# A change to a kernel

A Trainium2 kernel in raw Bass. Each change is traced through the code before it is run; then its result is given, and at the end why.

## The inputs

From the reference program:

~~~python
kernel_name = 'mk_perceiver_d1_seqx_r8_071ef0'
~~~

The reference program's inputs, by name, type and shape:

~~~text
x: float32 [16, 64, 256]
ctx_2048: float32 [16, 1601, 256]
mask_BxSxS2_ff0: float32 [16, 64, 1601]
L0_xattn_wq: float32 [256, 256]
L0_xattn_bq: float32 [256]
L0_xattn_wk: float32 [256, 256]
L0_xattn_bk: float32 [256]
L0_xattn_wv: float32 [256, 256]
L0_xattn_bv: float32 [256]
L0_xattn_wo: float32 [256, 256]
L0_xattn_bo: float32 [256]
L0_attn_W_Q: float32 [16, 256, 16]
L0_attn_W_K: float32 [16, 256, 16]
L0_attn_W_V: float32 [16, 256, 16]
L0_attn_W_G: float32 [256, 256]
L0_attn_W_O: float32 [256, 256]
L0_attn_gn_weight: float32 [256]
L0_attn_gn_bias: float32 [256]
L0_ffn_gate_w: float32 [16, 256]
L0_ffn_w_gate: float32 [16, 256, 176]
L0_ffn_w_up: float32 [16, 256, 176]
L0_ffn_w_down: float32 [16, 176, 256]
L0_ffn_sw_gate: float32 [256, 352]
L0_ffn_sw_up: float32 [256, 352]
L0_ffn_sw_down: float32 [352, 256]
~~~

## The kernel

This version passes the check below. Parts that the changes do not touch are left out, as marked.

~~~python
from contextlib import ExitStack
import concourse.bass as bass
from concourse import mybir
from concourse.alu_op_type import AluOpType as ALU
F32 = mybir.dt.float32
BF16 = mybir.dt.bfloat16
F32R = mybir.dt.float32r
ACT = mybir.ActivationFunctionType
AX = mybir.AxisListType
P = 128
B, N, C = 16, 64, 256
L = 1601
H, D = 16, 16
KC = C // P
HH = H // KC
TILES = B * N // P
PAIRS = H // 2
LT = -(-L // P)
LAST = L - (LT - 1) * P
NC4 = 4
# ... lines 21 to 24 left out
CM = CH[:-1] + [LM - CO[-1]]
E, I, TOPK = 16, 176, 4
IS = 2 * I
MT = E * I // P
ST = -(-IS // P)
JT = MT + ST
LANES = 4
ROUND = 12582912.0
BIG = 3.0e38
LN_EPS, Q_EPS, GN_EPS = 1e-5, 1e-8, 1e-5
def perceiver_program(nc, x, ctx_t, mask, wq, wk_t, wv_t, wo, bq, bo_b, bv_b, w_qkvg, w_o, gnw_b, gnb_b,
                      gate_t, w_gu, w_dn, ident, half_sel, group_sel, fold_sel, cos_t, sin_t, decay, expand, bk, out):
    with ExitStack() as ctx:
        def sem(name):
            return ctx.enter_context(nc.semaphore(name))
        def sb(stack, name, shape, dt=F32):
            return stack.enter_context(nc.sbuf_tensor(name, shape, dt))
        events = {}
        def ev(name):
            if name not in events:
                events[name] = sem(name)
            return events[name]
        def need(e, name, t):
            e.wait_ge(ev(name), t + 1)
        def hold(e):
            e.nop(nofuse=True)
        bank_s = [ctx.enter_context(nc.psum_tensor(f"scores{n}", [P, 512], F32)) for n in range(3)]
        bank_t = [ctx.enter_context(nc.psum_tensor(f"turned{n}", [P, 512], F32)) for n in range(2)]
        bank_x = ctx.enter_context(nc.psum_tensor("kv_proj", [P, 512], F32))
        bank_c = ctx.enter_context(nc.psum_tensor("chain", [P, 512], F32))
        bank_o = ctx.enter_context(nc.psum_tensor("attn_out", [P, 512], F32))
        ident_f = sb(ctx, "ident_f", [P, P])
        ident_b = sb(ctx, "ident_b", [P, P], BF16)
        o_all = sb(ctx, "o_all", [P, TILES, C])
        qt_all = sb(ctx, "qt_all", [P, KC, TILES * P])
        wo_qt = sb(ctx, "wo_qt", [P, KC, C], BF16)
        swo_b = sb(ctx, "swo_b", [P, C])
        half = sb(ctx, "half", [P, HH])
# ... lines 63 to 75 stand in the diff
            bks = sb(ph, "bks", [P, KC])
            s_wkv, s_wsp = sem("wkv_loaded"), sem("wkv_split")
            s_raw = [sem(f"ctx_loaded{n}") for n in range(2)]
            s_hi, s_split = sem("ctx_high"), sem("ctx_split")
            s_mk = [sem(f"mask_loaded{s}") for s in range(2)]
            s_k, s_v = sem("k_item_done"), sem("v_item_done")
            s_khi, s_klo, s_vo = sem("keys_high"), sem("keys_low"), sem("values_out")
            s_sc = sem("scores_done")
            s_ttr = sem("scores_masked")
            s_nm = sem("neg_max_ready")
            s_exp = sem("exp_done")
            s_t = sem("turned")
            s_ta, s_td = sem("turned_out_act"), sem("turned_out_dve")
            s_pv = sem("pv_done")
            s_oc = sem("attn_out_copied")
            s_om, s_ot = sem("attn_out_masked"), sem("attn_out_heads")
            s_otk, s_rc, s_tok = sem("attn_tokens"), sem("sums_inverted"), sem("attn_tokens_out")
            s_qm, s_qh, s_qb = sem("queries_masked_done"), sem("queries_high"), sem("queries_set")
            LASTI = TILES - 1
            SLOTS = 2 * PAIRS
            VN = -(-LT // 2)
            VC = [-(-min((c + 1) * CT, LT) // 2) if c < NC4 - 1 else VN for c in range(NC4)]
            def after(e, s, n):
                if not (isinstance(n, int) and n <= 0):
                    e.wait_ge(s, n)
            def load(sp, b, c):
                if not (isinstance(b, int) and b == 0 and c < 2):
                    sp.wait_ge(s_split, 4 * b + c - 1)
                sp.dma_start(raw[c % 2][:, :, 0:CM[c]],
                             ctx_t[b].rearrange("(k p) l -> p k l", p=P)[:, :, CO[c]:CO[c] + CM[c]]).then_inc(s_raw[c % 2], 16)
            def load_mask(sp, b, s):
                for j in range(2):
                    sp.dma_start(mk[s][j * N:(j + 1) * N, :], mask[b]).then_inc(s_mk[s], 16)
            def split(pool, b, c):
                n = 4 * b + c
                pool.wait_ge(s_raw[c % 2], 16 * (2 * b + c // 2 + 1))
                if not (isinstance(b, int) and b == 0):
                    pool.wait_ge(s_k, 8 * b - 3 + c)
                    pool.wait_ge(s_v, VN * b - VN + VC[c])
# ... lines 115 to 117 left out
                pool.tensor_tensor(cx[c][:, 1], raw[c % 2][:, :, 0:CM[c]], cx[c][:, 0].bitcast(F32),
                                   ALU.subtract).then_inc(s_split, 1)
# ... lines 120 to 168 left out
            with ExitStack() as first:
# ... lines 170 to 184 left out
                def lane_sb(name, shape, dt=F32):
                    return [sb(first, f"{name}{a}", shape, dt) for a in lanes]
# ... lines 187 to 245 left out
                    def link(ins):
                        done[0] += 1
                        ins.then_inc(s_wdve, 1)
                        dve.wait_ge(s_wdve, done[0])
# ... lines 250 to 274 left out
                        def each(instruction, after=None, name=None):
                            for a in lanes:
                                if n[0]:
                                    dve.wait_ge(s_link[a], LINKS * r + n[0])
                                if after:
                                    need(dve, after, LANES * r + a)
                                hold(dve)
                                instruction(a).then_inc(ev(name) if name else s_link[a], 1)
                            if not name:
                                n[0] += 1
# ... lines 285 to 320 left out
                def _(pe):
                    pe.wait_ge(ev("w_int_ready"), 1)
                    for m in range(2):
# ... lines 324 to 327 left out
                        mm.then_inc(ev("w_turned"), 1)
# ... lines 329 to 333 left out
                    with pe.Fori(0, TILES // LANES) as r:
                        for a in lanes:
# ... lines 336 to 340 left out
                            mm.then_inc(ev("q_int_turned"), 1)
                        for a in lanes:
                            need(pe, "q_xit_ready", LANES * r + a)
                            for k in range(KC):
                                mm = pe.matmul(bank_q[a][:, 0:C], xit[a][:, k, :], wq_qt[:, k, :],
                                               start=(k == 0), stop=(k == KC - 1))
                            mm.then_inc(ev("q_proj_done"), 1)
                        for a in lanes:
                            need(pe, "q_tok_ready", LANES * r + a)
                            for j in range(KC):
                                mm = pe.transpose(bank_q[a][:, j * P:(j + 1) * P], qtok[a][:, j * P:(j + 1) * P], ident_f[:, :])
                            mm.then_inc(ev("q_turned"), 1)
                        need(pe, "q_set", LANES * r + LANES - 1)
                    pe.wait_ge(s_wsp, 2)
                    for n in range(8):
# ... lines 356 to 358 left out
                        if n < VN:
                            if n:
                                pe.wait_ge(s_vo, n)
# ... lines 362 to 366 left out
            sums = [sb(ph, f"sums{s}", [P, PAIRS]) for s in range(2)]
            rtok = sb(ph, "rtok", [P, 2, PAIRS])
            oc = [sb(ph, f"out_copied{m}", [P, 4, 2, N]) for m in range(KC)]
            om = sb(ph, "out_masked", [P, 4, 2, N])
# ... lines 371 to 387 stand in the diff
                    pool.wait_ge(s_oc, 4 * hs + 4)
                    after(pool, s_ot, hs)
                    hold(pool)
                    pool.tensor_tensor(om[:, :, :, :], oc[m][:, :, :, :],
                                       group[:, :].unsqueeze(1).unsqueeze(3).to_broadcast([P, 4, 2, N]),
                                       ALU.mult).then_inc(s_om, 1)
                    pool.wait_ge(s_om, hs + 1)
                    hold(pool)
                    pool.tensor_tensor(ot[s][:, 4 * m:4 * m + 4, :], om[:, :, 0, :], om[:, :, 1, :], ALU.add).then_inc(s_ot, 1)
                def tile(i, first, last):
                    for h in range(4):
                        hs, s, m = 4 * i + h, h // 2, h % 2
# ... lines 400 to 405 stand in the diff
                            for c in range(NC4):
# ... lines 407 to 417 stand in the diff
                    hs, m, s = 4 * i + h, h % 2, (h // 2) % 2
                    if m == 0 and c == 0:
                        pe.wait_ge(s_qb, 2 * i + h // 2 + 1)
                    pe.wait_ge(s_klo, 4 * hs + c + 1)
                    cols = slice(CO[c], CO[c] + CM[c])
                    for k, (z, keys_part) in enumerate(((0, kh), (1, kh), (0, kl))):
                        for j in range(4):
# ... lines 425 to 427 left out
                            mm = pe.matmul(bank_4[j][:, 0:CM[c]], qb[s][r, m, z].rearrange("p h n -> p (h n)"),
                                           keys_part[r, m, cols], start=(k == 0), stop=(k == 2))
                            if k == 2:
                                mm.then_inc(s_sc, 1)
                def turn(i, u, g):
                    n = SLOTS * i + u
                    if g == 0:
                        pe.wait_ge(s_exp, n + 1)
                        after(pe, s_ta, 3 * n - 1)
                    elif g == 1:
                        after(pe, s_ta, 3 * n)
                    elif g == 2:
                        pe.wait_ge(s_ta, 3 * n + 1)
                    else:
                        pe.wait_ge(s_td, n + 1)
                    for q, lt in enumerate(range(4 * g, min(4 * g + 4, LT))):
                        rows = LAST if lt == LT - 1 else P
                        mm = pe.transpose(bank_t[g % 2][0:rows, q * P:(q + 1) * P],
                                          sm[(u // 4) % 2][u % 4][:, lt * P:lt * P + rows], ident_f[:, :])
                    mm.then_inc(s_t, 1)
                def pv(n, u, b, project):
# ... lines 449 to 451 left out
                    if u % PAIRS == 0:
                        pe.wait_ge(s_vo, VN * b + VN)
                    if project:
                        pe.wait_ge(s_klo, 10 + n)
                    else:
                        pe.wait_ge(s_oc, n - 1)
                        if u == PAIRS - 1:
                            pe.wait_ge(s_vo, VN * B)
                        elif u == PAIRS + 4:
                            pe.wait_ge(s_tok, B - 1)
                    bank = bank_v[(u + 1) % 2]
                    for lt in range(LT):
                        rows = LAST if lt == LT - 1 else P
                        z = lt % 4
                        mm = pe.matmul(bank[32 * z:32 * z + 32, 0:P], vt[s][0:rows, lt, m * P + 32 * j:m * P + 32 * j + 32],
                                       pt[u % 2][0:rows, lt, :], start=(lt < 4), stop=(lt >= LT - 4), skip_group_check=True)
                    mm.then_inc(s_pv, 1)
                def tokens(b, s, bank):
# ... lines 470 to 474 left out
                    for h in range(2):
                        mm = pe.matmul(bank[r, C + PAIRS * h:C + PAIRS * (h + 1)], ident_f[:, h * N:(h + 1) * N], sums[s][:, :],
                                       start=True, stop=True)
                    mm.then_inc(s_otk, 1)
                def tile(i, first, last):
                    for u in range(SLOTS):
                        n = SLOTS * i + u
                        h, j = u // 4, u % 4
                        b = 2 * i + u // PAIRS
                        project = not (last and h >= 2)
                        valued = u % PAIRS > 0 and not (last and u >= PAIRS)
                        turn(i, u, 0)
                        turn(i, u, 1)
                        if project:
                            if u % PAIRS == 1:
                                after(pe, s_oc, n - 2)
                            else:
# ... lines 492 to 497 stand in the diff
                                pe.wait_ge(s_klo, 9)
                            after(pe, s_oc, n - 1)
                            values(pe, u % PAIRS - 1, bank_v[(u + 1) % 2])
                        turn(i, u, 2)
                        turn(i, u, 3)
                        if u % PAIRS == 4 and not (first and u == 4):
                            if valued:
                                pe.wait_ge(s_vo, VN * (b + 1) + u % PAIRS)
# ... lines 506 to 511 stand in the diff
                        if not (first and u == 0):
                            pv(n - 1, u - 1 if u else SLOTS - 1, 2 * i + (u - 1) // PAIRS, project)
                for c in range(NC4):
                    scores(0, 0, c)
                scores(0, 1, 0)
                tile(0, True, False)
                with pe.Fori(1, LASTI) as i:
                    tile(i, False, False)
                tile(LASTI, False, True)
# ... lines 521 to 526 stand in the diff
                    ii, uu = (i, u) if u < SLOTS else (i + 1, u - SLOTS)
                    h, j = uu // 4, uu % 4
                    s, m = h // 2, h % 2
                    act.wait_ge(s_nm, 4 * ii + h + 1)
# ... lines 531 to 533 left out
                def turned_out(i, u, g):
# ... lines 535 to 539 left out
                    act.activation(pt[u % 2][0:rows, 4 * g:4 * g + k, :],
                                   bank_t[g % 2][0:rows, 0:k * P].rearrange("p (t n) -> p t n", t=k), ACT.Copy).then_inc(s_ta, 1)
                def out_copied(n, u):
                    m, j = (u // 4) % 2, u % 4
                    act.wait_ge(s_pv, n + 1)
                    act.activation(oc[m][:, j, :, :].rearrange("p h n -> p (h n)"), bank_v[(u + 1) % 2][:, 0:P],
                                   ACT.Copy).then_inc(s_oc, 1)
                def tile(i, first, last):
                    for u in range(SLOTS):
                        n = SLOTS * i + u
                        h, j = u // 4, u % 4
                        b = 2 * i + u // PAIRS
                        project = not (last and h >= 2)
                        valued = u % PAIRS > 0 and not (last and u >= PAIRS)
                        if not (first and u < 2):
                            uo = (u - 2) % SLOTS
                            if uo % 4 == 0:
                                after(act, s_om, 4 * i + (u - 2) // 4 - 1)
                            out_copied(n - 2, uo)
                        early = j != 3 and not (last and u + 1 >= SLOTS)
                        late = j == 3 and not (last and u + 1 >= SLOTS)
                        if early:
                            exp(i, u + 1)
                        turned_out(i, u, 0)
                        if late:
                            exp(i, u + 1)
                        if project:
                            keys_high(act, 4 * (h % 2) + j, 9 + n, bank_v[u % 2])
                        if valued:
# ... lines 569 to 574 stand in the diff
                    tile(i, False, False)
# ... lines 576 to 581 stand in the diff
                    hs, m, s = 4 * i + h, h % 2, (h // 2) % 2
                    if c == 0 and m == 0:
                        dve.wait_ge(s_mk[s], 32 * (i + h // 4) + 32)
                        hold(dve)
                    for j in range(4):
# ... lines 587 to 590 left out
                        dve.tensor_tensor_reduce(
                            out=sm[m][j][:, CO[c]:CO[c] + CH[c]], in0=bank_4[j][:, 0:CH[c]],
                            in1=mk[s][:, CO[c]:CO[c] + CH[c]], scale=-1.0, scalar=BIG, op0=ALU.add, op1=ALU.min,
                            accum_out=nmax[:, m, j, c:c + 1]).then_inc(s_ttr, 1)
                    if c == NC4 - 1:
                        dve.wait_ge(s_ttr, 16 * hs + 16)
                        after(dve, s_exp, 4 * hs - 4)
                        hold(dve)
                        dve.tensor_reduce(nmin[:, m, :], nmax[:, m, :, :], AX.X, ALU.min).then_inc(s_nm, 1)
# ... lines 600 to 605 left out
                def tokens_out(b, t, s, bank):
                    r = slice(s * N, (s + 1) * N)
                    dve.wait_ge(s_otk, b + 1)
                    dve.reciprocal(rtok[r, :, :].rearrange("p h a -> p (h a)"), bank[r, C:C + 2 * PAIRS]).then_inc(s_rc, 1)
                    dve.wait_ge(s_rc, b + 1)
                    hold(dve)
                    dve.tensor_tensor(o_all[r, bass.ds(t, 1), :].rearrange("p t (a h d) -> p (t a) h d", a=PAIRS, d=D),
                                      bank[r, 0:C].rearrange("p (a h d) -> p a h d", a=PAIRS, d=D),
                                      rtok[r, :, :].rearrange("p h a -> p a h").unsqueeze(3)
                                      .to_broadcast([N, PAIRS, 2, D]), ALU.mult).then_inc(s_tok, 1)
                def tile(i, first, last):
                    for u in range(SLOTS):
                        n = SLOTS * i + u
                        h, j = u // 4, u % 4
                        turned_out(i, u)
                        if not (last and h >= 2):
                            keys_low(dve, 4 * (h % 2) + j, 9 + n, bank_v[u % 2])
                        if u % PAIRS == 4 and not (first and u == 4):
                            b = 2 * i + u // PAIRS - 1
                            tokens_out(b, i if u > PAIRS else i - 1, 1 - u // PAIRS, bank_v[(u + 1) % 2])
# ... lines 626 to 631 stand in the diff
                tile(0, True, False)
                with dve.Fori(1, LASTI) as i:
# ... lines 634 to 645 stand in the diff
        comb = sb(keep, "comb", [3 * E, TILES * P], BF16)
        wex = sb(keep, "expand", [3 * E, MT, P], BF16)
        mx = sb(keep, "route_max", [P, TILES])
        es = sb(keep, "route_exp", [P, TILES, E])
# ... lines 650 to 660 left out
        s_wex, s_wl = sem("expand_loaded"), [sem(f"expert_w{n}") for n in range(2)]
        s_guh, s_gu, s_dh, s_dp = sem("wgu_high"), sem("wgu_split"), sem("wdn_high"), sem("wdn_split")
        s_ud, s_dn = sem("up_mm"), sem("down_done")
        def load_weights(sp, j, b):
            if not (isinstance(j, int) and j < 2):
                sp.wait_ge(s_dp, j - 1)
            sp.dma_start(wgu[b][:, :, :, :], w_gu[j]).then_inc(s_wl[b], 16)
            sp.dma_start(wdn[b][:, :], w_dn[j]).then_inc(s_wl[b], 16)
        def split_weights(pool, j, b, r):
# ... lines 670 to 676 left out
            pool.tensor_tensor(wgu_p[b][:, 1], wgu[b][:, :, :, :], wgu_p[b][:, 0].bitcast(F32), ALU.subtract).then_inc(s_gu, 1)
# ... lines 678 to 682 left out
            pool.tensor_tensor(wdn_p[b][:, 1], wdn[b][:, :], wdn_p[b][:, 0].bitcast(F32), ALU.subtract).then_inc(s_dp, 1)
        with ExitStack() as ph:
            lanes = range(TILES)
            def lane_sb(name, shape, dt=F32, n=TILES):
                return [sb(ph, f"{name}{a}", shape, dt) for a in range(n)]
            def flat(ap):
                return ap.rearrange("p h d -> p (h d)")
            def halves(ap):
# ... lines 691 to 719 stand in the diff
            ht, x3s = rqt, rkt
            rqb = lane_sb("ret_q_blocks", [P, KC, 2, HH, N], n=2)
            ret = lane_sb("ret_scores", [P, KC, HH * N], n=2)
            gs = lane_sb("gate", [P, C])
            sc = lane_sb("o_scales", [P, 4])
            stats = lane_sb("ln_stats", [P, 6])
            mv = lane_sb("ln_mean_var", [P, 2])
            rstd = lane_sb("ln_rstd", [P, 2])
# ... lines 728 to 747 stand in the diff
            def spread_heads(e, a, m, s):
                q = rqt[a][:, m, s * N:(s + 1) * N].unsqueeze(1).to_broadcast([P, HH, N])
                return e.tensor_tensor(rqb[a % 2][:, m, s], q, half[:, :].unsqueeze(2).to_broadcast([P, HH, N]), ALU.mult)
            @blk.gpsimd
            def _(pool):
                def root(name, on, dst, src, eps):
                    for a in on:
                        need(pool, name, a)
                        hold(pool)
                        pool.tensor_scalar(src(a), src(a), eps, None, ALU.add).then_inc(ev(name + "_eps"), 1)
# ... lines 758 to 768 stand in the diff
                    pool.tensor_tensor(gs[a][:, :], gs[a][:, :], gnw[:, :], ALU.mult).then_inc(ev("gate_wb"), 1)
                def spread_lane(a):
                    need(pool, "rq_ready", a)
                    if a >= 2:
# ... lines 773 to 778 left out
                for k in range(1, TILES + 2):
                    if k + 1 < TILES:
                        spread_lane(k + 1)
                    if k >= 2:
                        root("gn", [k - 2], lambda a: gst[a][:, 2, :], lambda a: gst[a][:, 1, :], GN_EPS)
                root("ln3", lanes, lambda a: rstd[a][:, 1:2], lambda a: mv[a][:, 1:2], LN_EPS)
                for j in range(2):
# ... lines 786 to 792 stand in the diff
                        if n[a]:
                            dve.wait_ge(s_step[a], n[a])
                        if after:
                            need(dve, after, a)
                        instruction(a).then_inc(ev(name) if name else s_step[a], 1)
                        if not name:
# ... lines 799 to 822 stand in the diff
                    zs, zo = slice(8 * z, 8 * z + 8), slice(8 - 8 * z, 16 - 8 * z)
                    return dve.tensor_tensor(rb[a][:, :, zs].rearrange("p (a h) d -> p a h d", a=2), qk(a)[:, :, :, zo],
                                             sint[:, :, zs].unsqueeze(2).to_broadcast([P, 2, H, D // 2]), ALU.mult)
                for one in range(0, TILES, 2):
                    on = [one, one + 1]
                    each(lambda a: dve.tensor_tensor(ra[a][:, :, :].rearrange("p (a h) d -> p a h d", a=2), qk(a),
                                                     cost[:, :, :].unsqueeze(2).to_broadcast([P, 2, H, D]), ALU.mult),
                         after="qk_done", on=on)
# ... lines 831 to 837 left out
                def head_stats(a):
                    on = [a]
                    each(lambda a: dve.tensor_reduce(gst[a][:, 0, :], heads(bank_a[a][:, 0:C]), AX.X, ALU.add),
                         after="yr_done", on=on)
# ... lines 842 to 865 left out
                each(lambda a: dve.tensor_tensor(yc[a][:, :, :], yc[a][:, :, :], by_head(gst[a][:, 2, :]), ALU.mult),
                     after="gn_root")
                each(lambda a: dve.tensor_tensor(flat(yc[a][:, :, :]), flat(yc[a][:, :, :]), gs[a][:, :], ALU.mult),
                     after="gate_wb")
                each(lambda a: dve.tensor_tensor(flat(yc[a][:, :, :]), flat(yc[a][:, :, :]), gb[a][:, :], ALU.add),
                     name="h_ready")
                each(lambda a: dve.tensor_tensor(o_all[:, a, :], o_all[:, a, :], bank_a[a][:, 0:C], ALU.add),
                     after="wo_done")
                norm(lambda a: o_all[:, a, :], "ln3", 1, "xn3_ready")
                for a in lanes:
                    need(dve, "x3h_ready", a)
                    dve.tensor_tensor(x3l[:, :, bass.ds(a * P, P)], x3s[a][:, :, :], x3h[:, :, bass.ds(a * P, P)].bitcast(F32),
                                      ALU.subtract).then_inc(ev("x3l_ready"), 1)
            @blk.scalar
            def _(act):
                def each(after, dst, src, func, done, on=lanes):
# ... lines 882 to 889 stand in the diff
                        each("qk_turned", lambda a: flat(rkt[a][:, :, :]), lambda a: bank_a[a][:, C:2 * C], ACT.Copy, "rk_ready", [k])
                    if k:
                        each("vg_done", lambda a: rv[a][:, :], lambda a: bank_a[a][:, 0:C], ACT.Copy, "rv_ready", [k - 1])
                        each("vg_done", lambda a: gs[a][:, :], lambda a: bank_a[a][:, C:2 * C], ACT.Silu, "gate_ready", [k - 1])
                each("h_turned", lambda a: flat(ht[a][:, :, :]), lambda a: bank_a[a][:, 0:C], ACT.Copy, "ht_ready")
                each("xn3_turned", lambda a: flat(x3s[a][:, :, :]), lambda a: bank_a[a][:, 0:C], ACT.Copy, "x3s_ready")
                for a in lanes:
                    need(act, "x3s_ready", a)
                    act.activation(x3h[:, :, bass.ds((a) * P, P)], x3s[a][:, :, :],
                                   ACT.Copy).then_inc(ev("x3h_ready"), 1)
            @blk.tensor
            def _(pe):
                def turn(after, src, ident, bank, done):
                    for a in lanes:
                        need(pe, after, a)
                        for k in range(KC):
                            mm = pe.transpose(bank(a)[:, k * P:(k + 1) * P], src(a)[:, k * P:(k + 1) * P], ident)
# ... lines 907 to 920 stand in the diff
                        rot = flat(ra[k][:, :, :])
                        for c in range(2 * KC):
                            mm = pe.transpose(bank_a[k][:, c * P:(c + 1) * P], rot[:, c * P:(c + 1) * P], ident_f[:, :])
                        mm.then_inc(ev("qk_turned"), 1)
                    if k:
                        project("rk_ready", lambda a: bank_a[a][:, :], xnt, lambda c: wr[:, c, 2 * C:4 * C], "vg_done", [k - 1])
                def ret_scores(a, m):
# ... lines 928 to 933 left out
                    for s in range(2):
                        mm = pe.matmul(bank_a[a][s * N:(s + 1) * N, :], rkt[a][:, m, s * N:(s + 1) * N],
                                       flat(rqb[a % 2][:, m, s]), start=True, stop=True)
                    mm.then_inc(ev(f"ret_done{m}"), 1)
                def ret_values(a):
                    need(pe, "ret_ready1", a)
                    need(pe, "rv_ready", a)
                    for h in range(H):
                        for s in range(2):
                            mm = pe.matmul(bank_a[a][s * N:(s + 1) * N, h * D:(h + 1) * D],
                                           ret[a % 2][s * N:(s + 1) * N, h // HH, (h % HH) * N:(h % HH + 1) * N],
                                           rv[a][s * N:(s + 1) * N, h * D:(h + 1) * D], start=True, stop=True)
                    mm.then_inc(ev("yr_done"), 1)
# ... lines 947 to 1093 left out
                def link(ins):
                    done[0] += 1
                    ins.then_inc(s_rt, 1)
                    dve.wait_ge(s_rt, done[0])
# ... lines 1098 to 1138 left out
    half = (p[:, None] // D == np.arange(HH)[None]).astype(f)
# ... lines 1140 to 1144 left out
    scale = xscale[None, :] ** (pos[:, None] / f(64))
    inv_freq = f(1.0) / f(10000.0) ** (np.arange(hd, dtype=f) / f(hd))
    sinu = pos[:, None] * inv_freq[None, :]
    cos_t = np.zeros((P, 2, D), f)
    sin_t = np.zeros((P, 2, D), f)
    for a, sc in enumerate((scale, f(1.0) / scale)):
# ... lines 1151 to 1157 left out
    decay = np.where(n >= m, gammas[None, :, None] ** np.maximum(n - m, 0).astype(f), 0.0).astype(f)
    rows = np.arange(MT * P)
    expand = np.zeros((3 * E, MT * P), f)
    for part in range(3):
        for e in range(E):
            expand[part * E + e] = rows // I == e
    expand = expand.reshape(3 * E, MT, P).astype(np.uint16) * np.uint16(0x3F80)
# ... lines 1165 to 1190 left out
        w_qkvg=np.concatenate([heads(g["L0_attn_W_Q"], True), heads(g["L0_attn_W_K"], True),
                               heads(g["L0_attn_W_V"], False), g["L0_attn_W_G"]], 1),
        w_o=g["L0_attn_W_O"], gnw_b=row(g["L0_attn_gn_weight"]), gnb_b=row(g["L0_attn_gn_bias"]),
        gate_t=g["L0_ffn_gate_w"].T, w_gu=np.stack([w_g, w_u], 2), w_dn=w_d,
# ... lines 1195 to 1203 left out
~~~

## The check

Each version is built for the chip and then run in the instruction-level simulator with its race detector on. The run must end, and the outputs must be finite and agree with the reference within bounds. A version can fail by a data race, a semaphore race, a deadlock, NaN or inf, wrong values, a read of memory that it has not written, or a refusal by the build. The simulator fills memory that was never written with NaN and refuses most reads of bytes that still belong to an earlier tile.

## Change 1, to the kernel above

~~~diff
--- before.py
+++ after.py
@@ -63,13 +63,23 @@
         fold = sb(ctx, "fold", [P, 2 * D])
         group = sb(ctx, "group", [P, 2])
         half_exp = sb(ctx, "power", [P, H])
+        values0 = sb(ctx, "values0", [P, LT, C])
+        mask0 = sb(ctx, "mask0", [P, L])
+        wr = values0[:, 0:4 * KC, :].rearrange("p (k z) c -> p k (z c)", k=KC)
+        dec = values0[:, 4 * KC:4 * KC + 4, :].rearrange("p z (h n) -> p (z h) n", n=N)
+        wor = mask0[:, 0:KC * C].rearrange("p (k n) -> p k n", k=KC)
+        gnw, gnb = mask0[:, 2 * C:3 * C], mask0[:, 3 * C:4 * C]
+        gw = mask0[:, 4 * C:4 * C + KC * E].rearrange("p (k n) -> p k n", k=KC)
+        cost = mask0[:, 5 * C:5 * C + 2 * D].rearrange("p (a d) -> p a d", a=2)
+        sint = mask0[:, 5 * C + 2 * D:5 * C + 4 * D].rearrange("p (a d) -> p a d", a=2)
+        s_ld = sem("chain_loaded")
         with ExitStack() as ph:
             raw = [sb(ph, f"ctx_raw{n}", [P, KC, CM[3]]) for n in range(2)]
             cx = [sb(ph, f"ctx_parts{c}", [P, 2, KC, CM[c]], F32R) for c in range(NC4)]
-            mk = [sb(ph, f"mask{s}", [P, L]) for s in range(2)]
+            mk = [mask0, sb(ph, "mask1", [P, L])]
             kh = sb(ph, "keys_hi", [P, KC, LM], F32R)
             kl = sb(ph, "keys_lo", [P, KC, LM], F32R)
-            vt = [sb(ph, f"values{s}", [P, LT, C]) for s in range(2)]
+            vt = [values0, sb(ph, "values1", [P, LT, C])]
             qb = [sb(ph, f"queries{s}", [P, KC, 2, 2, N], F32R) for s in range(2)]
             qm = sb(ph, "queries_masked", [P, KC, 2, N])
             w_kv = sb(ph, "w_kv", [P, 2, 2, KC, C], F32R)
@@ -371,17 +381,122 @@
             ot = [sb(ph, f"out_heads{s}", [P, PAIRS, N]) for s in range(2)]
             bank_4 = [bank_s[0], bank_s[1], bank_s[2], bank_o]
             bank_v = [bank_x, bank_c]
+            xs = sb(ph, "x_tile", [P, C])
+            bo = sb(ph, "bo", [P, C])
+            bv = sb(ph, "bv", [P, C])
+            oi = sb(ph, "o_int", [P, C], BF16)
+            oqt = sb(ph, "o_int_t", [P, KC, P], BF16)
+            fs = sb(ph, "front_scales", [P, 4])
+            fst = sb(ph, "front_stats", [P, 6])
+            fmv = sb(ph, "front_mean_var", [P, 2])
+            frs = sb(ph, "front_rstd", [P, 2])
+            s_bvo, s_xl, s_xb = sem("biases_loaded"), sem("x_tile_loaded"), sem("x_bias_added")
+            s_fd, s_oi, s_oqt, s_y = sem("front_dve"), sem("o_int_ready"), sem("o_int_t_ready"), sem("y_copied")
+            s_mv, s_fe, s_rs, s_xn, s_xnt = (sem("front_moments"), sem("front_var_eps"), sem("front_rstd_ready"), sem("xn2_ready"),
+                                             sem("xn2_t_ready"))
+            s_ft = sem("front_mm")
+            def o_tile(t):
+                return o_all[:, bass.ds(t, 1), :].rearrange("p t c -> p (t c)")
+            def front_pe(pe, t, step, bank):
+                if step == 0:
+                    pe.wait_ge(s_oi, t + 1)
+                    hold(pe)
+                    for k in range(KC):
+                        mm = pe.transpose(bank[:, :].bitcast(BF16)[:, k * P:(k + 1) * P], oi[:, k * P:(k + 1) * P], ident_b[:, :])
+                elif step == 1:
+                    pe.wait_ge(s_oqt, t + 1)
+                    for k in range(KC):
+                        mm = pe.matmul(bank[:, 0:C], oqt[:, k, :], wo_qt[:, k, :], start=(k == 0), stop=(k == KC - 1))
+                else:
+                    pe.wait_ge(s_xn, t + 1)
+                    for k in range(KC):
+                        mm = pe.transpose(bank[:, k * P:(k + 1) * P], xs[:, k * P:(k + 1) * P], ident_f[:, :])
+                mm.then_inc(s_ft, 1)
+            def front_act(act, t, step, bank):
+                act.wait_ge(s_ft, 3 * t + step + 1)
+                if step == 0:
+                    act.activation(oqt[:, :, :].rearrange("p k n -> p (k n)"), bank[:, :].bitcast(BF16)[:, 0:C], ACT.Copy).then_inc(s_oqt, 1)
+                elif step == 1:
+                    hold(act)
+                    act.activation(o_tile(t), bank[:, 0:C], ACT.Identity, scale=fs[:, 1:2]).then_inc(s_y, 1)
+                else:
+                    act.wait_ge(s_qb, 2 * t + 2)
+                    hold(act)
+                    act.activation(qt_all[:, :, bass.ds(t * P, P)], bank[:, 0:C].rearrange("p (k n) -> p k n", k=KC),
+                                   ACT.Copy).then_inc(s_xnt, 1)
+            def front_dve(dve, t, part):
+                def link(k, ins):
+                    ins.then_inc(s_fd, 1)
+                    dve.wait_ge(s_fd, 9 * t + k)
+                    hold(dve)
+                o = o_tile(t)
+                if part == 0:
+                    if isinstance(t, int) and t == 0:
+                        dve.wait_ge(s_bvo, 32)
+                    dve.wait_ge(s_tok, 2 * t + 2)
+                    hold(dve)
+                    link(1, dve.tensor_tensor(o, o, bv[:, :], ALU.add))
+                    link(2, dve.tensor_reduce(fs[:, 0:1], o, AX.X, ALU.max, apply_absolute_value=True))
+                    link(3, dve.tensor_scalar(fs[:, 1:2], fs[:, 0:1], 1.0 / 127.0, Q_EPS, ALU.mult, ALU.max))
+                    link(4, dve.reciprocal(fs[:, 2:3], fs[:, 1:2]))
+                elif part == 1:
+                    link(5, dve.tensor_scalar(o, o, fs[:, 2:3], 127.0, ALU.mult, ALU.min))
+                    link(6, dve.tensor_scalar(o, o, -127.0, ROUND, ALU.max, ALU.add))
+                    dve.tensor_scalar(oi[:, :], o, -ROUND, None, ALU.add).then_inc(s_oi, 1)
+                elif part == 2:
+                    dve.wait_ge(s_y, t + 1)
+                    hold(dve)
+                    link(7, dve.tensor_tensor(o, o, swo_b[:, :], ALU.mult))
+                    dve.wait_ge(s_xb, t + 1)
+                    hold(dve)
+                    link(8, dve.tensor_tensor(o, o, xs[:, :], ALU.add))
+                    link(9, dve.bn_stats(fst[:, :], o))
+                    dve.bn_aggr(fmv[:, :], fst[:, :]).then_inc(s_mv, 1)
+                else:
+                    dve.wait_ge(s_rs, t + 1)
+                    hold(dve)
+                    dve.tensor_scalar(xs[:, :], o, fmv[:, 0:1], frs[:, 1:2], ALU.subtract, ALU.mult).then_inc(s_xn, 1)
+            def front_pool(pool, t, part):
+                if part == 0:
+                    pool.wait_ge(s_xl, 16 * t + 16)
+                    hold(pool)
+                    pool.tensor_tensor(xs[:, :], xs[:, :], bo[:, :], ALU.add).then_inc(s_xb, 1)
+                else:
+                    pool.wait_ge(s_mv, t + 1)
+                    hold(pool)
+                    pool.tensor_scalar(frs[:, 0:1], fmv[:, 1:2], LN_EPS, None, ALU.add).then_inc(s_fe, 1)
+                    pool.wait_ge(s_fe, t + 1)
+                    hold(pool)
+                    pool.tensor_tensor(frs[:, 1:2], frs[:, 0:1], half_exp[:, 0:1], ALU.pow).then_inc(s_rs, 1)
+            def load_x(sp, t):
+                if not (isinstance(t, int) and t == 0):
+                    sp.wait_ge(s_ft, 3 * t)
+                sp.dma_start(xs[:, :], x[bass.ds(t * P, P), :]).then_inc(s_xl, 16)
             blk = ph.enter_context(nc.Block())
             @blk.sync
             def _(sp):
-                for c in range(2, NC4):
-                    load(sp, 1, c)
-                with sp.Fori(0, LASTI) as i:
+                def tile(i):
                     for s in range(2):
                         for c in range(NC4):
                             load(sp, 2 * i + 2 + s, c)
                         sp.wait_ge(s_ttr, 32 * (2 * i + s + 1))
                         load_mask(sp, 2 * i + 2 + s, s)
+                for c in range(2, NC4):
+                    load(sp, 1, c)
+                sp.dma_start(bv[:, :], bv_b).then_inc(s_bvo, 16)
+                sp.dma_start(bo[:, :], bo_b).then_inc(s_bvo, 16)
+                load_x(sp, 0)
+                tile(0)
+                with sp.Fori(1, LASTI) as i:
+                    tile(i)
+                    load_x(sp, i)
+                sp.wait_ge(s_pv, SLOTS * LASTI + PAIRS)
+                sp.wait_ge(s_ttr, 32 * (B - 1))
+                for dst, src in ((wr, w_qkvg), (wor, w_o), (gw, gate_t)):
+                    sp.dma_start(dst, src.rearrange("(k p) n -> p k n", p=P)).then_inc(s_ld, 16)
+                for dst, src in ((gnw, gnw_b), (gnb, gnb_b), (cost, cos_t), (sint, sin_t), (dec, decay)):
+                    sp.dma_start(dst, src).then_inc(s_ld, 16)
+                load_x(sp, LASTI)
             @blk.gpsimd
             def _(pool):
                 def heads_out(hs, s, m):
@@ -400,6 +515,10 @@
                         b = 2 * i + s
                         if m == 0 and not (last and s == 1):
                             spread(pool, b + 1, 1 - s)
+                        if h == 0 and not first:
+                            front_pool(pool, i - 1, 0)
+                        if h == 3 and not first:
+                            front_pool(pool, i - 1, 1)
                         if not (first and h == 0):
                             heads_out(hs - 1, ((h - 1) // 2) % 2, 1 - m)
                         if m == 1 and not last:
@@ -407,11 +526,14 @@
                                 split(pool, b + 2, c)
                 for c in range(NC4):
                     split(pool, 1, c)
+                pool.wait_ge(s_bvo, 32)
                 tile(0, True, False)
                 with pool.Fori(1, LASTI) as i:
                     tile(i, False, False)
                 tile(LASTI, False, True)
                 heads_out(4 * LASTI + 3, 1, 1)
+                front_pool(pool, LASTI, 0)
+                front_pool(pool, LASTI, 1)
             @blk.tensor
             def _(pe):
                 def scores(i, h, c):
@@ -492,6 +614,12 @@
                                 pe.wait_ge(s_vo, VN * (b + 1) + max(u % PAIRS - 1, 0))
                             if u % PAIRS == 5 and not (first and u == 5):
                                 pe.wait_ge(s_tok, b)
+                            if u == 9 and not first:
+                                pe.wait_ge(s_oqt, i)
+                            if u == 11 and not first:
+                                pe.wait_ge(s_y, i)
+                            if u == 0 and not first:
+                                after(pe, s_xnt, i - 1)
                             keys(pe, 2 * i + (h + 2) // 2, 4 * (h % 2) + j, bank_v[u % 2])
                         if valued:
                             if first and u == 1:
@@ -506,6 +634,12 @@
                             else:
                                 pe.wait_ge(s_oc, n - 1)
                             tokens(b - 1, 1 - u // PAIRS, bank_v[(u + 1) % 2])
+                        if u in (8, 10, 15) and not first:
+                            if valued:
+                                pe.wait_ge(s_vo, VN * (b + 1) + u % PAIRS)
+                            else:
+                                pe.wait_ge(s_oc, n - 1)
+                            front_pe(pe, i - 1, {8: 0, 10: 1, 15: 2}[u], bank_v[(u + 1) % 2])
                         hh, c = (h + 2, 0) if j == 3 else (h + 1, j + 1)
                         if not (last and hh > 3):
                             scores(i, hh, c)
@@ -521,6 +655,8 @@
                 pv(SLOTS * TILES - 1, SLOTS - 1, B - 1, False)
                 pe.wait_ge(s_oc, SLOTS * TILES - 1)
                 tokens(B - 1, 1, bank_v[1])
+                for step in range(3):
+                    front_pe(pe, LASTI, step, bank_v[0])
             @blk.scalar
             def _(act):
                 def exp(i, u):
@@ -569,6 +705,8 @@
                             values_out(act, 1 - u // PAIRS, u % PAIRS - 1, VN * (b + 1) + u % PAIRS, bank_v[(u + 1) % 2])
                         turned_out(i, u, 2)
                         turned_out(i, u, 3)
+                        if u in (8, 10, 15) and not first:
+                            front_act(act, i - 1, {8: 0, 10: 1, 15: 2}[u], bank_v[(u + 1) % 2])
                 exp(0, 0)
                 tile(0, True, False)
                 with act.Fori(1, LASTI) as i:
@@ -576,6 +714,8 @@
                 tile(LASTI, False, True)
                 for n in (SLOTS * TILES - 2, SLOTS * TILES - 1):
                     out_copied(n, n % SLOTS)
+                for step in range(3):
+                    front_act(act, LASTI, step, bank_v[0])
             @blk.vector
             def _(dve):
                 def masked(i, h, c):
@@ -626,6 +766,8 @@
                         hh, c = (h + 2, 0) if j == 3 else (h + 1, j + 1)
                         if not (last and hh > 3):
                             masked(i, hh, c)
+                        if u in (4, 5, 11, 13) and not first:
+                            front_dve(dve, i - 1, {4: 0, 5: 1, 11: 2, 13: 3}[u])
                 for c in range(NC4):
                     masked(0, 0, c)
                 masked(0, 1, 0)
@@ -634,12 +776,14 @@
                     tile(i, False, False)
                 tile(LASTI, False, True)
                 tokens_out(B - 1, LASTI, 1, bank_v[1])
+                for part in range(4):
+                    front_dve(dve, LASTI, part)
         chain_and_experts(nc, ctx, sb, sem, ev, need, hold, bank_s, bank_t, bank_x, bank_c, bank_o, ident_f, ident_b,
-                          o_all, half, half_exp, wo_qt, swo_b, x, bo_b, bv_b, w_qkvg, w_o, gnw_b, gnb_b, gate_t,
-                          w_gu, w_dn, cos_t, sin_t, decay, expand, out)
+                          o_all, half, half_exp, qt_all, wr, wor, gw, gnw, gnb, cost, sint, dec, s_ld,
+                          w_gu, w_dn, expand, out)
 def chain_and_experts(nc, ctx, sb, sem, ev, need, hold, bank_s, bank_t, bank_x, bank_c, bank_o, ident_f, ident_b,
-                      o_all, half, half_exp, wo_qt, swo_b, x, bo_b, bv_b, w_qkvg, w_o, gnw_b, gnb_b, gate_t,
-                      w_gu, w_dn, cos_t, sin_t, decay, expand, out):
+                      o_all, half, half_exp, qt_all, wr, wor, gw, gnw, gnb, cost, sint, dec, s_ld,
+                      w_gu, w_dn, expand, out):
     with ExitStack() as keep:
         x3h = sb(keep, "x3_high", [P, KC, TILES * P], F32R)
         x3l = sb(keep, "x3_low", [P, KC, TILES * P], F32R)
@@ -691,29 +835,14 @@
                 return ap.rearrange("p (k n) -> p k n", k=KC)
             def heads(ap):
                 return ap.rearrange("p (h d) -> p h d", d=D)
-            bo = sb(ph, "bo", [P, C])
-            bv = sb(ph, "bv", [P, C])
-            wr = sb(ph, "wr", [P, KC, 4 * C])
-            wor = sb(ph, "wor", [P, KC, C])
-            gnw = sb(ph, "gnw", [P, C])
-            gnb = sb(ph, "gnb", [P, C])
-            gw = sb(ph, "gw", [P, KC, E])
-            cost = sb(ph, "cost", [P, 2, D])
-            sint = sb(ph, "sint", [P, 2, D])
-            dec = sb(ph, "dec", [P, H, N])
             oc = lane_sb("work", [P, C])
             xn = oc
             yc = [heads(b[:, :]) for b in oc]
-            x_t = lane_sb("work_t", [P, C])
-            oi = [b[:, 0:P].bitcast(BF16) for b in x_t]
-            oqt = [halves(b[:, P:C].bitcast(BF16)) for b in x_t]
-            xnt = [halves(b[:, :]) for b in x_t]
-            xb = sb(ph, "xb_ret_v", [P, TILES, C])
-            rv = [xb[:, a, :] for a in lanes]
+            xnt = [qt_all[:, :, a * P:(a + 1) * P] for a in lanes]
+            rv = lane_sb("ret_v", [P, C])
             ra = lane_sb("rotated", [P, 2 * H, D])
             rb = lane_sb("rot_sin", [P, 2 * H, D])
             ysq = [b[:, 0:H, :] for b in ra]
-            oq = [flat(b[:, 0:H, :]) for b in rb]
             gb = [flat(b[:, H:2 * H, :]) for b in rb]
             rqt = lane_sb("ret_q_t", [P, KC, P])
             rkt = lane_sb("ret_k_t", [P, KC, P])
@@ -728,20 +857,10 @@
             gst = lane_sb("gn_stats", [P, 4, H])
             LANE_C = 3
             bank_a = [bank_t[0], bank_t[1], bank_x, bank_c, bank_s[0], bank_s[1], bank_s[2], bank_o]
-            s_bv, s_xb, s_ld = sem("bv_loaded"), sem("xb_loaded"), sem("chain_loaded")
             s_step = [sem(f"chain_dve{a}") for a in lanes]
             blk = ph.enter_context(nc.Block())
             @blk.sync
             def _(sp):
-                sp.dma_start(bv[:, :], bv_b).then_inc(s_bv, 16)
-                sp.dma_start(bo[:, :], bo_b).then_inc(s_xb, 16)
-                sp.dma_start(xb[:, :, :], x.rearrange("(t p) c -> p t c", p=P)).then_inc(s_xb, 16)
-                for dst, src in ((gnw, gnw_b), (gnb, gnb_b)):
-                    sp.dma_start(dst[:, :], src).then_inc(s_ld, 16)
-                for dst, src in ((wr, w_qkvg), (wor, w_o), (gw, gate_t)):
-                    sp.dma_start(dst[:, :, :], src.rearrange("(k p) n -> p k n", p=P)).then_inc(s_ld, 16)
-                for dst, src in ((cost, cos_t), (sint, sin_t), (dec, decay)):
-                    sp.dma_start(dst[:, :, :], src).then_inc(s_ld, 16)
                 sp.dma_start(wex[:, :, :], expand.bitcast(BF16)).then_inc(s_wex, 16)
                 for j in range(2):
                     load_weights(sp, j, j)
@@ -758,11 +877,6 @@
                         need(pool, name + "_eps", a)
                         pool.tensor_tensor(dst(a), src(a), half_exp[:, 0:dst(a).shape[1]], ALU.pow)\
                             .then_inc(ev(name + "_root"), 1)
-                pool.wait_ge(s_xb, 32)
-                pool.tensor_tensor(xb[:, :, :], xb[:, :, :], bo[:, :].unsqueeze(1).to_broadcast([P, TILES, C]),
-                                   ALU.add).then_inc(ev("xb_ready"), 1)
-                pool.wait_ge(s_ld, 16 * 8)
-                root("ln2", lanes, lambda a: rstd[a][:, 0:1], lambda a: mv[a][:, 1:2], LN_EPS)
                 def gate_terms(a):
                     need(pool, "gate_ready", a)
                     pool.tensor_tensor(gb[a][:, :], gs[a][:, :], gnb[:, :], ALU.mult)
@@ -786,7 +900,6 @@
                     split_weights(pool, j, j, 0)
             @blk.vector
             def _(dve):
-                dve.wait_ge(s_bv, 16)
                 n = [0] * TILES
                 def each(instruction, after=None, name=None, on=lanes):
                     for a in on:
@@ -799,24 +912,11 @@
                             n[a] += 1
                 def by_head(ap):
                     return ap.unsqueeze(2).to_broadcast([P, H, D])
-                each(lambda a: dve.tensor_tensor(oc[a][:, :], o_all[:, a, :], bv[:, :], ALU.add))
-                each(lambda a: dve.tensor_reduce(sc[a][:, 0:1], oc[a][:, :], AX.X, ALU.max, apply_absolute_value=True))
-                each(lambda a: dve.tensor_scalar(sc[a][:, 1:2], sc[a][:, 0:1], 1.0 / 127.0, Q_EPS, ALU.mult, ALU.max))
-                each(lambda a: dve.reciprocal(sc[a][:, 2:3], sc[a][:, 1:2]))
-                each(lambda a: dve.tensor_scalar(oc[a][:, :], oc[a][:, :], sc[a][:, 2:3], 127.0, ALU.mult, ALU.min))
-                each(lambda a: dve.tensor_scalar(oq[a][:, :], oc[a][:, :], -127.0, ROUND, ALU.max, ALU.add))
-                each(lambda a: dve.tensor_scalar(oi[a][:, :], oq[a][:, :], -ROUND, None, ALU.add), name="oi_ready")
-                each(lambda a: dve.scalar_tensor_tensor(oq[a][:, :], bank_a[a][:, 0:C], sc[a][:, 1:2], swo_b[:, :],
-                                                        ALU.mult, ALU.mult), after="y_done")
-                dve.wait_ge(ev("xb_ready"), 1)
-                each(lambda a: dve.tensor_tensor(o_all[:, a, :], oq[a][:, :], xb[:, a, :], ALU.add))
                 def norm(src, name, col, done):
                     each(lambda a: dve.bn_stats(stats[a][:, :], src(a)))
                     each(lambda a: dve.bn_aggr(mv[a][:, :], stats[a][:, :]), name=name)
                     each(lambda a: dve.tensor_scalar(xn[a][:, :], src(a), mv[a][:, 0:1], rstd[a][:, col:col + 1],
                                                      ALU.subtract, ALU.mult), after=name + "_root", name=done)
-                norm(lambda a: o_all[:, a, :], "ln2", 0, "xn2_ready")
-                dve.wait_ge(s_ld, 16 * 8)
                 def qk(a):
                     return bank_a[a][:, :].rearrange("p (a h d) -> p a h d", a=2, d=D)
                 def sin_part(a, z):
@@ -882,8 +982,6 @@
                     for a in on:
                         need(act, after, a)
                         act.activation(dst(a), src(a), func).then_inc(ev(done), 1)
-                each("oi_turned", lambda a: flat(oqt[a][:, :, :]), lambda a: bank_a[a][:, :].bitcast(BF16)[:, 0:C], ACT.Copy, "oqt_ready")
-                each("xn2_turned", lambda a: flat(xnt[a][:, :, :]), lambda a: bank_a[a][:, 0:C], ACT.Copy, "xnt_ready")
                 for k in range(TILES + 1):
                     if k < TILES:
                         each("qk_turned", lambda a: flat(rqt[a][:, :, :]), lambda a: bank_a[a][:, 0:C], ACT.Copy, "rq_ready", [k])
@@ -907,14 +1005,13 @@
                         mm.then_inc(ev(done), 1)
                 def project(after, dst, lhs, rhs, done, on=lanes):
                     for a in on:
-                        need(pe, after, a)
+                        if after:
+                            need(pe, after, a)
                         for k in range(KC):
                             mm = pe.matmul(dst(a), lhs[a][:, k, :], rhs(k), start=(k == 0), stop=(k == KC - 1))
                         mm.then_inc(ev(done), 1)
-                turn("oi_ready", lambda a: oi[a], ident_b[:, :], lambda a: bank_a[a][:, :].bitcast(BF16), "oi_turned")
-                project("oqt_ready", lambda a: bank_a[a][:, 0:C], oqt, lambda k: wo_qt[:, k, :], "y_done")
-                turn("xn2_ready", lambda a: xn[a], ident_f[:, :], lambda a: bank_a[a], "xn2_turned")
-                project("xnt_ready", lambda a: bank_a[a][:, :], xnt, lambda k: wr[:, k, 0:2 * C], "qk_done")
+                pe.wait_ge(s_ld, 16 * 8)
+                project(None, lambda a: bank_a[a][:, :], xnt, lambda k: wr[:, k, 0:2 * C], "qk_done")
                 for k in range(TILES + 1):
                     if k < TILES:
                         need(pe, "qk_rot", k)
~~~

### Trace

1. The diff, in order.
   - Buffers: `values0` and `mask0` move to `ctx`. Views `wr, dec, wor, gnw, gnb, gw, cost, sint` alias them, with semaphore `s_ld`.
   - New phase buffers `xs, bo, bv, oi, oqt, fs, fst, fmv, frs`, semaphores, and the `front_*` helpers.
   - Sync: trip 0 is peeled, `load_x` is added, and eight chain loads follow waits on `s_pv` and `s_ttr`.
   - Pool: front parts at h 0 and 3, and a wait on `s_bvo`.
   - PE: front steps at u = 8, 10, 15, with guards at u = 9, 11, 0 inside the key-projection branch.
   - Scalar: steps at u = 8, 10, 15. Vector: parts at u = 4, 5, 11, 13. All have tails after the last tile.
   - Chain: the front half is removed, `xnt` becomes `qt_all`, `rv` gets its own buffers, and PE alone waits on `s_ld`.

2. Do the aliases fit? LT = 13. `wr` takes planes 0..7 of `values0` (2 x 1024 elements) and `dec` takes planes 8..11 (16 x 64). In `mask0`, `wor` is 0:512, `gnw` 512:768, `gnb` 768:1024, `gw` 1024:1056, `cost` 1280:1312 and `sint` 1312:1344, all below 1601. They are disjoint.

3. Can the chain loads hit live data? `s_pv >= 16*7+8 = 120` means pv 0..119 are done, so batch 14, the last in `values0`, is consumed. Last-tile values (u 1..7) go to slot 1. `s_ttr >= 480` covers batches 0..14 at 32 each, and batch 14 is the last in `mask0`. Closed.

4. Are the weights read before they land? There are eight DMAs at 16, so 128, and PE waits for that before `project(None, ...)`. Vector reads `cost` after `qk_done`. Pool reads `gnb` after `gate_ready`, behind `vg_done`. Both follow PE's wait, so the removed waits on Vector and Pool leave no gap.

5. Space in the attention phase. Growth is 3*1024 + 512 + 512 + 56 = 4152 bytes. With CM[3] the largest chunk and LM about 1602, the readable terms are: ctx about 19432, raw 7200, parts 25632, masks 12808, keys 25632, values 26624, queries 5120, w_kv 8192, eight score rows 51232, pt 13312, output buffers 10240, small about 300. That is about 205700, and 209900 with the growth, against about 212800. The declarations of some buffers are left out; the printed part shows no overflow.

6. Does Vector read `bv` unguarded? Its wait on `s_bvo` needs an int t of 0, but the loop passes `i - 1`, so it is never emitted. Pool, however, waits `s_bvo >= 32` before tile 0. PE's tokens need pool's head outputs, and Vector's `tokens_out` waits on `s_otk` before part 0. That chain orders the read.

7. Semaphore counts.
   - `front_dve` has nine links per t. Part 0 for t = i-1 waits `s_tok >= 2i`, reached by `tokens_out` at the same u = 4.
   - `s_xl` gets loads 0, 1..6 and 7, so pool's last wait of 128 is met.
   - `load_x(t)` waits `s_ft >= 3t`, behind PE's last read of `xs`.
   - `fs`, `oi`, `fmv` and `frs` are rewritten only after `s_y`, `s_rs` or the `s_ft` to `s_xl` chain.

8. Deadlock in a middle tile? Pool at h = 3 waits `s_mv`, which Vector gives at u = 11. That needs `s_y` from Scalar at u = 10 and `s_xb` from pool at h = 0. Vector at u = 13 needs `s_rs`, and pool reaches it after `heads_out(4i+1)`, whose copies end at Scalar's u = 9. Sync's `load_x(i)` may block until u = 15, but the next context chunks are first split in tile i+1, h = 1. No cycle.

9. `qt_all` reuse: step 2 writes tile t after `s_qb >= 2t+2`, so both batches' queries are already spread. Closed.

10. PSUM before each front write. At u = 8, bank_v[1]: `s_oc >= n-1` covers pv index 16i+6. At u = 10 it covers 16i+8, or `s_vo` covers the values when `valued`, with the preceding waits covering the pv copy. At u = 15, bank_v[0]: index 16i+13 is copied. Each write is guarded.

11. PSUM after each front read, ordinary tile. Step 0 is protected by `pe.wait_ge(s_oqt, i)` at u = 9, step 1 by `s_y` at u = 11, and step 2 by `after(pe, s_xnt, i - 1)` at the next tile's u = 0, all before `keys` reuses the bank.

12. Last tile, i = 7, u = 9 and 11: `project` is false for h >= 2, so those guards vanish. At u = 9, pv index 8 uses bank_v[1]. Before it, `turn(i, 9, 2)` waits `s_ta >= 3n+1`, signalled by Scalar's group 0 of u = 9, issued after `front_act` of u = 8. The Trainium skill's PSUM page calls the ScalarE queue strict FIFO, so the read precedes. u = 11 closes alike.

13. Last tile, u = 15: what stands between step 2's read and the next write? PE transposes into bank_v[(15+1)%2] = bank_v[0] and raises `s_ft` to 21. Then `pv(126, 14, ...)` uses bank_v[1]. There is no tile 8, hence no `s_xnt` guard. The next line is `pv(SLOTS * TILES - 1, SLOTS - 1, B - 1, False)`, with bank = bank_v[(15+1)%2] = bank_v[0], columns 0:128 on all four partition groups.

14. Could the waits of that pv cover Scalar's step 2? `pe.wait_ge(s_oc, n - 1)` is 126, met by out_copied(125) at the start of Scalar's u = 15. The `u == PAIRS - 1` and `u == PAIRS + 4` branches do not apply. Opening lines of `pv` are left out. Its operand `pt[1]` comes from the turned-out groups, and Scalar issues groups 2 and 3 before `front_act(act, i - 1, 2, bank_v[0])`, so waiting for those does not cover the later activation either. Scalar starts that read at `s_ft >= 21`, the point at which PE is free to run pv 126 and 127. No printed line makes PE wait for `s_xnt = 7` here.

15. The tail steps reuse bank_v[0] too, but PE's step 0 waits `s_oi >= 8`, behind the last tokens. They add nothing earlier.

16. Forecast: the counts, aliases and DMA orders hold. The final pv's write to `kv_proj` is unordered with Scalar's read of tile 6's transposed normalised rows in the same bank and columns. A race report is expected on this pair, ahead of any value comparison.

Verdict before the run: it fails with a data race (chance of passing: 7 in 100).

### Result

The version failed with a data race.

~~~text
PsumBankConflict: PSUM bank conflict (core 0): PE WRITE(kv_proj) and the earlier Activation READ(kv_proj) both use PSUM bank 5, partitions 0-31, and nothing orders them: the earlier instruction is Activation instruction #923 and engine PE is only synchronized with Activation instructions through #922.
Prior Instruction I-6092 : ACT Activation out=[dt.float32@qt_all_set+768:[[2048, 128], [1024, 2], [1, 128]]] in=[dt.float32@kv_proj_set:[[512, 128], [1, 256]], 0, 1, 0] func=ActivationFunctionType.Copy  update:S[xn2_t_ready]++1
Current Instruction I-5038 :  PE Matmult wait:S[attn_out_copied]>=126 out=[dt.float32@kv_proj_set:[[512, 32], [1, 128]]] in=[dt.float32@probs_t1_set:[[1664, 128], [1, 128]], dt.float32@values1_set+224:[[3328, 128], [1, 32]]] start_tensor_calc=True stop_tensor_calc=False tile_size=(128, 32) tile_position=(0, 0) 
~~~

## Trying a fix

Steps 13 and 14 found this fault: I-5038 is the final `pv`, waiting `attn_out_copied` >= 126; I-6092, Activation #923, is tile 6's read, updating `xn2_t_ready`; PE is ordered through #922. The `s_xnt` guard sits only under `project`, so that `pv` needs its own.

~~~diff
--- before.py
+++ after.py
@@ -653,4 +653,5 @@
                     tile(i, False, False)
                 tile(LASTI, False, True)
+                pe.wait_ge(s_xnt, LASTI)
                 pv(SLOTS * TILES - 1, SLOTS - 1, B - 1, False)
                 pe.wait_ge(s_oc, SLOTS * TILES - 1)
~~~

Tiles 0 to 6 raise `s_xnt` to 7, which is `LASTI`, so the wait ends exactly after the racing read. Scalar reaches that read needing only `s_ft` 21, `s_qb` 14 and earlier `pv` results, none behind the new wait, so no deadlock arises. The eighth increment follows PE's tail steps and is ordered after the wait. No buffer is added. A hidden fault in the tail or the chain remains the main risk. Chance of passing: 88 in 100.

The patched version passed the check.

The pass confirms the cause and the cure: the added wait names the increment on the racing copy, and it adds only the order that was missing. The patched version was not run on a chip. "needing only `s_ft` 21, `s_qb` 14 and earlier `pv` results" is false: in queue order Scalar also passes waits such as `act.wait_ge(s_nm, 4 * ii + h + 1)` and `after(act, s_om, ...)`. None depends on the new wait. No other place to mend shows in the printed code.

## Why change 1 failed

The deciding rule, from the Trainium skill's PSUM page, is that accesses by two engines to one bank and quadrant must be ordered. Before the change, the front half ran in the chain's own block, after these last `pv` calls, so Scalar had no such copy to race. By that page an overlap on a chip raises `PSUM_COLLISION` and can corrupt the read. No chip run shows it (not run).

The trace in hindsight. The trace reached the real cause. Steps 13 and 14 decided it, and both hold.

Step 14 noted that the opening lines of `pv` are left out. The message settles this: they bring no wait that orders the copy. Step 5 rests on left-out chunk sizes and declarations, but the program was built and simulated, so space was no obstacle. Step 15 rests on left-out lines of `tokens`; the patched version ran through those tail steps with no report. Step 12's closure by `s_ta` fits the code, and the patched version passed with no further guard on steps 0 and 1.

To carry over. When work is interleaved into a pipelined loop and its PSUM bank is protected by waits inside a conditional branch, check the last trip and the calls after the loop for the next access to each bank by another engine, and for a wait that orders it after the read, for example on the reader's own increment or, as in step 12, on an increment of a later compute instruction in the reader's queue.
